# A change to a kernel

A Trainium2 kernel in raw Bass. Each change is traced through the code before it is run; then its result is given, and at the end why.

## The inputs

The reference program's inputs, by name, type and shape:

~~~text
L0_attn_a_u: float32 [16, 256, 128]
L0_attn_a_A_log: float32 [64]
L0_attn_a_D: float32 [128]
L0_attn_a_C_re: float32 [128, 64]
L0_attn_a_C_im: float32 [128, 64]
L0_attn_a_log_dt: float32 [128]
L0_attn_b_W_attn: float32 [768, 128]
L0_attn_b_W_proj: float32 [128, 512]
L0_ffn_Wg: float32 [128, 8]
L0_ffn_bg: float32 [8]
L0_ffn_W1: float32 [8, 128, 256]
L0_ffn_b1: float32 [8, 256]
L0_ffn_W2: float32 [8, 256, 128]
L0_ffn_b2: float32 [8, 128]
~~~

## The kernel

This version passes the check below. Parts that the changes do not touch are left out, as marked.

~~~python
import math
from contextlib import ExitStack
from dataclasses import dataclass
import numpy as np
import concourse.bass as bass
from concourse import mybir
F32 = mybir.dt.float32
F16 = mybir.dt.float16
U32 = mybir.dt.uint32
I32 = mybir.dt.int32
ALU = mybir.AluOpType
ACT = mybir.ActivationFunctionType
AX_X = mybir.AxisListType.X
P = 128
BATCH, SEQ, D = 16, 256, 128
HALVES = SEQ // P
TILES = BATCH * HALVES
STATES = 64
EXPERTS, HIDDEN = 8, 256
HBLK = HIDDEN // P
HEADS, SETS = 16, 4
HD = D // HEADS
EPS = 1e-5
FREQ = 2 * SEQ
BANK = 512
QUARTER = 64
QUARTERS = SEQ // QUARTER
GROUPS = D // 4
# ... lines 29 to 31 left out
CONV_TILES = CONV_BATCHES * HALVES
FFN_TILES = 4
FFN_CHUNKS = TILES // FFN_TILES
CH = FFN_TILES * P
# ... lines 36 to 51 stand in the diff
WSCALE = 64.0
WG_SCALE = 1024.0
W_MIN, W_MAX, B1_MAX = 2.0 ** -3, 2.0 ** 7, 2.0 ** 13
B2_SCALE = 4.0
# ... lines 56 to 60 left out
ROWS = 2 * LANES * HD
def dft_constants():
# ... lines 63 to 67 left out
    cos_last = cos[:P].copy()
# ... lines 69 to 72 left out
    sin_packed = sin.copy()
# ... lines 74 to 78 left out
    def by_sample(m):
        return np.ascontiguousarray(m.T.reshape(HALVES, P, m.shape[0]).transpose(1, 0, 2)).astype(np.float32)
# ... lines 81 to 98 left out
def build_in(nc, dr, out, ctx):
    def sb(name, shape, dt=F32, of=ctx):
        return of.enter_context(nc.sbuf_tensor(name, shape, dt))
    def sem(name):
        return ctx.enter_context(nc.semaphore(name))
    psum = ctx.enter_context(nc.psum_tensor("psum", [P, 8 * BANK], F32))
    def bank(n):
        return psum[:, n * BANK:(n + 1) * BANK]
# ... lines 107 to 115 left out
    normed = sb("normed", [P, TILES, D])
# ... lines 117 to 121 left out
    eye = sb("eye", [P, P])
# ... lines 123 to 128 left out
    w2 = sb("w2_parts", [P, 2, EXPERTS * HBLK, D], F16)
    b2, b2_parts = sb("b2", [EXPERTS, D]), sb("b2_parts", [COMB_ROWS, CH], F16)
    eye_half = sb("eye_half", [P, P], F16)
    wqkv = sb("wqkv", [P, (SETS + 2) * D])
    wqkv_parts = sb("wqkv_parts", [P, 2, SETS + 2, D], F16)
    wproj = sb("wproj", [P, SETS, D])
# ... lines 135 to 142 left out
    with ExitStack() as own:
        w1_whole = sb("w1_whole", [P, EXPERTS, HIDDEN], of=own)
        w2_whole = sb("w2_whole", [P, EXPERTS * HBLK, D], of=own)
        b2_whole = sb("b2_whole", [COMB_ROWS, CH], of=own)
        tap_cols = sb("tap_in", [P, 2 * 2 * GROUPS + QUARTER + 1], of=own)
        skip_d = sb("skip_d", [1, D], of=own)
        folded = sb("folded", [P, 2, 2, BANK], of=own)
# ... lines 150 to 156 left out
        tap_rows = sb("tap_rows", [P, GROUPS // LANES, 2 * QUARTER], of=own)
        ktap = sb("ktap", [P, HALVES, D], of=own)
        khat = sb("khat", [P, 5, D], of=own)
        prod = sb("prod", [P, 2, 4, BANK], of=own)
        yhat = sb("yhat", [P, 2, 4, BANK], of=own)
    with ExitStack() as own:
        at_x = sb("at_x", [P, 2, 2, SEQ], F16, of=own)
# ... lines 164 to 179 stand in the diff
    with ExitStack() as own:
        hidden_whole = sb("hidden_whole", [P, HRING, HBLK, CH], of=own)
        gen_w1 = sb("gen_w1", [P, EXPERTS, HIDDEN], of=own)
        gen_w2 = sb("gen_w2", [P, EXPERTS * HBLK, D], of=own)
    with ExitStack() as own:
        gen_xt = sb("gen_xt", [P, SEQ], of=own)
        gen_qk = sb("gen_qk", [P, SETS + 1, SEQ], of=own)
        gen_v = sb("gen_v", [P, HALVES, D], of=own)
        q_h, k_h = sb("gen_q_head", [HD, SETS, SEQ], of=own), sb("gen_k_head", [HD, SEQ], of=own)
        v_h = sb("gen_v_head", [P, HALVES, HD], of=own)
# ... lines 190 to 195 left out
        o_h = sb("gen_out", [P, SETS * HALVES, HD], of=own)
        gen_tok, gen_rows = sb("gen_out_tokens", [P, SETS * D], of=own), sb("gen_out_rows", [P, SETS * P], of=own)
    BH = BATCH * HEADS
    kept_x = nc.dram_tensor("kept_x", [P, TILES, D], F32, kind="Internal").ap()
    scratch = nc.dram_tensor("qk_parts", [2, ROWS, QUADS, SETS + 2, SEQ], F16, kind="Internal").ap()
    dq = nc.dram_tensor("gen_q", [BH, SETS, HD, SEQ], F32, kind="Internal").ap()
    dk = nc.dram_tensor("gen_k", [BH, HD, SEQ], F32, kind="Internal").ap()
    dv = nc.dram_tensor("gen_v_rows", [BH, SEQ, HD], F32, kind="Internal").ap()
    do = nc.dram_tensor("gen_o", [BH, SETS, SEQ, HD], F32, kind="Internal").ap()
# ... lines 205 to 208 left out
    s_cols, s_small, s_forward, s_taps, s_inverse, s_w1, s_w2, s_expw, s_attw = (sem(n) for n in (
        "landed_tap_cols", "landed_small", "landed_forward", "landed_taps", "landed_inverse", "landed_w1", "landed_w2",
        "landed_expert_rows", "landed_attn_weights"))
    s_x = [sem(f"landed_x{i}") for i in range(CONV_CHUNKS)]
    s_kept, s_stored = sem("kept_x_stored"), sem("out_stored")
# ... lines 214 to 221 left out
    def new_norm(tag):
        return Norm(*(sem(f"{tag}_{n}") for n in ("bn_stats", "bn_aggr", "var_eps", "rstd", "normed")))
    conv_norm, expert_norm, mixed_norm = new_norm("conv"), new_norm("expert"), new_norm("mixed")
    half_ready = sem("minus_half_set")
    dt_ready, z_ready, leaped, weight_zeroed, weight_ready, gridded, gridded_too, powered, tapped = (sem(n) for n in (
        "neg_a_dt", "z_ready", "leaped", "weight_zeroed", "weight_ready", "gridded", "gridded_by_gpsimd", "powered",
        "tapped"))
    ktap_copied, khat_up, khat_copied = sem("ktap_copied"), sem("khat_up"), sem("khat_copied")
    ktap_moved, skip_added = sem("ktap_moved"), sem("skip_added")
    rows_first, rows_second, taps_turned = sem("first_tap_rows"), sem("second_tap_rows"), sem("taps_turned")
    scaled, high_cut, w1_low, w2_low, qkv_low = (sem(n) for n in (
        "weights_scaled", "high_cut", "w1_low_cut", "w2_low_cut", "qkv_low_cut"))
    wg_high, wg_cut, logits_begun = sem("wg_high_cut"), sem("wg_cut"), sem("logits_begun")
    b2_scaled, b2_high, b2_cut = sem("b2_scaled"), sem("b2_high_cut"), sem("b2_cut")
    transformed, multiplied, combined, inverted, conv_out = (sem(n) for n in (
        "transformed", "multiplied", "combined", "inverted", "conv_out"))
    conv_negated, offset_ready, mean_negated, route_offset, conv_normed, fold_first, summed_up, differed = (sem(n) for n in (
        "conv_mean_negated", "offset_ready", "mean_negated", "route_offset", "conv_normed_by_scalar", "first_folded", "fold_sums", "fold_differences"))
    xt_up, xt_copied, xt_high, xt_low, logit_up, routed, gap_exp = (sem(n) for n in (
        "xt_up", "xt_copied", "xt_high", "xt_low", "logits_up", "routed", "gap_exp"))
    combt_up, combt_copied, base_up, based = (sem(n) for n in ("comb_t_up", "comb_t_copied", "base_up", "based"))
    last_down, last_accum = sem("last_expert_down"), sem("last_expert_accumulated")
    hid_up, relued, low_first, low_second, down_up, accum = (sem(n) for n in (
        "hidden_up", "relued", "low_first_half", "low_second_half", "down_up", "accumulated"))
    STEPS = 13
    STACK = 2 * 2 * LANES * 16
    ranged, range_up, counted, count_up, judged = (sem(n) for n in (
        "weight_ranged", "weight_range_up", "counted", "count_up", "judged"))
    zeroed, at_up, at_high, at_low, qkv_up, hi_done, lo_done, v_up, v_copied = (sem(n) for n in (
# ... lines 251 to 258 stand in the diff
    g_pe, g_act, g_dve, g_dma = (sem(n) for n in ("gen_tensor", "gen_scalar", "gen_vector", "gen_dma"))
    l_in, l_p, l_v, l_t, l_a, l_out = (sem(n) for n in (
        "loop_loads", "loop_tensor", "loop_vector", "loop_inverse", "loop_scalar", "loop_stores"))
    IN, PEN, VN, AN, OUTN = 16 * (2 + HALVES), 3, 5, 2, 16 * SETS
# ... lines 263 to 272 left out
    first = Experts(0, False, stream, mixed, hidden_first, hidden_parts_first, w1, w2)
# ... lines 274 to 292 left out
    def vector_norm_tiles(e, norm, i, x, t0, n):
        e.wait_ge(norm.rstd, i + 1)
        for t in range(t0, t0 + n):
            last = e.tensor_scalar(normed[:, t, :], x[:, t, :], meanvar[:, t, 0:1], rstd[:, t:t + 1],
# ... lines 297 to 301 left out
        tiles = range(ch * CONV_TILES, (ch + 1) * CONV_TILES)
# ... lines 303 to 313 left out
    def gpsimd_conv_offset(e, ch):
        tiles = slice(ch * CONV_TILES, (ch + 1) * CONV_TILES)
        e.tensor_scalar(offset[:, tiles], meanvar[:, tiles, 0], -1.0, None, ALU.mult).then_inc(conv_negated, 1)
        e.wait_ge(conv_norm.rstd, ch + 1)
        e.wait_ge(conv_negated, ch + 1)
        e.tensor_tensor(offset[:, tiles], offset[:, tiles], rstd[:, tiles], ALU.mult).then_inc(offset_ready, 1)
# ... lines 320 to 332 left out
    def vector_fold_first(e):
        wait_to_fold(e, 0)
        fold(e, 0, 0, ALU.add).then_inc(fold_first, 1)
        fold(e, 0, 1, ALU.subtract).then_inc(fold_first, 1)
# ... lines 337 to 339 left out
    def vector_fold(e, ch):
        wait_to_fold(e, ch)
        fold(e, ch, 1, ALU.subtract).then_inc(differed, 1)
    def sync_loads(e):
# ... lines 344 to 348 left out
        e.dma_start(eye[:], dr["c_eye"]).then_inc(s_small, 16)
# ... lines 350 to 366 left out
        e.dma_start(wproj[:], dr["w_proj_rows"]).then_inc(s_attw, 16)
# ... lines 368 to 373 left out
    def scalar_taps(e):
        e.wait_ge(s_cols, 16)
        e.activation(neg_a[:], tap_cols[:, 4 * GROUPS + QUARTER:], ACT.Exp)
        e.activation(dt[:], log_dt, ACT.Exp).then_inc(dt_ready, 1)
# ... lines 378 to 381 left out
        for i, (lo, hi) in enumerate(GRIDS):
            if i + 1 == len(GRIDS):
                e.wait_ge(tapped, 1)
                e.copy(tap_rows[:, 0:LANES, :].rearrange("p g l -> p (g l)"), bank(6)).then_inc(rows_first, 1)
            e.wait_ge(gridded, i + 1)
            piece = powers[:, lo:hi, :].rearrange("p n l -> p (n l)")
            e.activation(piece, piece, ACT.Exp).then_inc(powered, 1)
# ... lines 389 to 393 left out
        for i, (lo, hi) in enumerate(((0, 4), (4, 5))):
            e.wait_ge(khat_up, i + 1)
            e.copy(khat[:, lo:hi, :], bank(7 - i)[:, 0:(hi - lo) * P]).then_inc(khat_copied, 1)
    def ktap_move(s, r):
        turned = psum[QUARTER * s:QUARTER * (s + 1), 4 * BANK:6 * BANK]
# ... lines 399 to 408 left out
    def vector_taps(e):
        e.wait_ge(dt_ready, 1)
        e.tensor_scalar(z[:], dt[:], neg_a[:, 0:1], -1.0, ALU.mult, ALU.mult).then_inc(z_ready, 1)
# ... lines 412 to 415 left out
        for j in range(2):
            rows = slice(j * STATES, (j + 1) * STATES)
# ... lines 418 to 425 left out
        e.tensor_copy(tap_rows[:, LANES:, :].rearrange("p g l -> p (g l)"), bank(7)).then_inc(rows_second, 1)
# ... lines 427 to 436 left out
    def tensor_taps(e):
        e.wait_ge(weight_ready, 1)
        for g in range(GROUPS):
# ... lines 440 to 442 left out
            lane, at = g % LANES, g // LANES * 2 * QUARTER
# ... lines 444 to 449 left out
        for half, landed in enumerate((rows_first, rows_second)):
# ... lines 451 to 468 left out
    def scalar_scale(e, whole, source, landed, count):
        e.wait_ge(landed, count)
        e.mul(whole, source, WSCALE).then_inc(scaled, 1)
    def scalar_cut(e, i, whole):
        e.wait_ge(scaled, i + 1)
        e.copy(CUTS[i][1][0], whole).then_inc(high_cut, 1)
    def scalar_conv(e):
# ... lines 476 to 485 left out
        e.mul(wg_parts[:, 0:EXPERTS], wg[:], WG_SCALE).then_inc(wg_high, 1)
        e.mul(b2_whole[:], b2_whole[:], B2_SCALE).then_inc(b2_scaled, 1)
        e.wait_ge(b2_scaled, 1)
        e.copy(b2_parts[:], b2_whole[:]).then_inc(b2_high, 1)
# ... lines 490 to 492 left out
    def gpsimd_cut_biases(e):
        low = slice(COMB, 2 * COMB)
        e.wait_ge(b2_high, 1)
        e.tensor_tensor(b2_parts[low, :], b2_whole[low, :], b2_parts[low, :], ALU.subtract).then_inc(b2_cut, 1)
    def vector_cut_routing(e):
        e.wait_ge(wg_high, 1)
        e.scalar_tensor_tensor(out=wg_parts[:, EXPERTS:], in0=wg[:], scalar=WG_SCALE, in1=wg_parts[:, 0:EXPERTS],
                               op0=ALU.mult, op1=ALU.subtract).then_inc(wg_cut, 1)
    def gpsimd_low_weights(e, i, n):
        flat, (high, low) = CUTS[i]
        share = flat.shape[1] // CONV_CHUNKS
        cols = slice(n * share, (n + 1) * share)
# ... lines 505 to 532 left out
    def gpsimd_combine(e, ch, f):
# ... lines 534 to 537 left out
        e.tensor_tensor(yhat[:, s, f, :], prod[:, f, 0, :], prod[:, f, 1, :], ALU.subtract).then_inc(combined, 1)
# ... lines 539 to 541 left out
    def tensor_inverse(e, ch):
# ... lines 543 to 545 left out
        for h in range(HALVES):
            if ch:
                e.wait_ge(conv_out, HALVES * (ch - 1) + h + 1)
            if ch in APART:
                blocks = ((0, 0), (1, 1)) if h == 0 else ((2, 2), (3, 3))
            else:
                blocks = ((0, 0), (1, 1), (2 + 2 * h, 2), (3 + 2 * h, 3))
# ... lines 553 to 584 left out
        tiles = slice(ch * FFN_TILES, (ch + 1) * FFN_TILES)
# ... lines 586 to 615 left out
    def scalar_xt(e, m, ch):
# ... lines 617 to 620 left out
        e.copy(xt[:, s, :], bank(6)).then_inc(xt_copied, 1)
        if not m.whole:
            e.copy(xt_parts[:, s, 0, :], bank(6)).then_inc(xt_high, 1)
    def gpsimd_xt_low(e, m, ch):
        s = ch % 2
        e.wait_ge(xt_high, m.at + ch + 1)
        e.tensor_tensor(xt_parts[:, s, 1, :], xt[:, s, :], xt_parts[:, s, 0, :], ALU.subtract).then_inc(xt_low, 1)
    def logits_whole(m, ch):
        return m.whole or ch == 1 or (m is first and ch == 0)
    def tensor_logits(e, m, ch):
# ... lines 631 to 639 left out
        for i in range(FFN_TILES):
# ... lines 641 to 644 left out
            else:
                to = bias_bank(m, ch)[:, 2 * i * EXPERTS:2 * (i + 1) * EXPERTS]
# ... lines 647 to 649 left out
    def vector_top(e, m, ch):
# ... lines 651 to 656 left out
        else:
# ... lines 658 to 661 left out
            e.scalar_tensor_tensor(out=logits[:, s], in0=made[:, :, 1], scalar=1.0 / WG_SCALE, in1=logits[:, s],
                                   op0=ALU.mult, op1=ALU.add).then_inc(routed, 1)
# ... lines 664 to 671 left out
        e.tensor_tensor(gap[:, s, :], top[:, s, :, 1], top[:, s, :, 0], ALU.subtract).then_inc(routed, 1)
    def scalar_gap(e, m, ch):
        n, s = m.at + ch, ch % 2
        e.wait_ge(routed, STEPS * n + 4)
        e.activation(gap[:, s, :], gap[:, s, :], ACT.Exp).then_inc(gap_exp, 1)
    def vector_pick(e, m, ch):
        n, s = m.at + ch, ch % 2
        at = STEPS * n
# ... lines 680 to 685 left out
        e.tensor_tensor(wpair[:, s, 1, :], wpair[:, s, 0, :], gap[:, s, :], ALU.mult).then_inc(routed, 1)
# ... lines 687 to 690 left out
    def vector_comb(e, m, ch):
        n, s = m.at + ch, ch % 2
        at = STEPS * n
# ... lines 694 to 700 left out
        if n >= 2:
            e.wait_ge(accum, EXPERTS * (n - 1))
# ... lines 703 to 707 left out
        e.tensor_scalar(comb_y[:, s], comb[:, s], 1.0 if m.whole else 1.0 / WSCALE, None, ALU.mult).then_inc(routed, 1)
        e.wait_ge(routed, at + 11)
        e.tensor_tensor(comb_parts[:, s, 2, :], whole, comb_parts[:, s, 0, :], ALU.subtract).then_inc(routed, 1)
# ... lines 711 to 725 left out
    def scalar_comb_t(e, m, ch):
# ... lines 727 to 730 left out
        if m.whole:
            e.copy(comb_t[:, s, :], bank(6)[0:EXPERTS, :]).then_inc(combt_copied, 1)
        else:
            e.copy(comb_rows[:, s, :], bank(6)[0:COMB_ROWS, 0:P]).then_inc(combt_copied, 1)
# ... lines 735 to 745 left out
    def vector_base(e, m, ch):
# ... lines 747 to 749 left out
        e.scalar_tensor_tensor(out=m.y[:, t0:t0 + FFN_TILES, :], in0=bias_bank(m, ch).rearrange("p (t m) -> p t m", m=D),
                               scalar=1.0 if m.whole else 1.0 / B2_SCALE, in1=m.x[:, t0:t0 + FFN_TILES, :],
                               op0=ALU.mult, op1=ALU.add).then_inc(based, 1)
    def tensor_up(e, m, ch, ex):
# ... lines 754 to 759 left out
        for k in range(HBLK):
# ... lines 761 to 763 left out
            cols = slice(k * P, (k + 1) * P)
            if m.whole:
                e.matmul(bank(u % 4), m.w1[:, ex, cols], xt[:, s, :], start=True, stop=True).then_inc(hid_up, 1)
# ... lines 767 to 771 left out
    def scalar_relu(e, m, ch, ex):
        i = (m.at + ch) * EXPERTS + ex
        r = i % HRING
        scale = 1.0 if m.whole else 1.0 / WSCALE
# ... lines 776 to 785 left out
    def vector_low(e, m, ch, ex):
# ... lines 787 to 789 left out
        e.tensor_tensor(m.hidden_parts[:, r, 1, 0, :], m.hidden[:, r, 0, :], m.hidden_parts[:, r, 0, 0, :],
                        ALU.subtract).then_inc(low_first, 1)
    def gpsimd_low(e, m, ch, ex):
# ... lines 793 to 795 left out
        e.tensor_tensor(m.hidden_parts[:, r, 1, 1, :], m.hidden[:, r, 1, :], m.hidden_parts[:, r, 0, 1, :],
                        ALU.subtract).then_inc(low_second, 1)
# ... lines 798 to 806 left out
    def tensor_down(e, m, ch, ex):
# ... lines 808 to 819 left out
        if i >= 2 and not is_last(m, ch, ex):
            e.wait_ge(accum, i - 1)
# ... lines 822 to 832 left out
    def vector_accumulate(e, m, ch, ex):
# ... lines 834 to 838 left out
        else:
            e.wait_ge(accum, i)
# ... lines 841 to 850 left out
        last.then_inc(accum, 1)
# ... lines 852 to 855 left out
    def vector_mixed_stats(e, ch):
        e.wait_ge(accum, EXPERTS * (ch + 1))
# ... lines 858 to 868 left out
    def vector_range(e, step):
# ... lines 870 to 884 left out
        elif step == EXPERTS + 2:
            e.wait_ge(ranged, EXPERTS + 2)
            e.wait_ge(counted, 3)
            e.tensor_scalar(within[:], extents[:], W_MIN * WSCALE, None, ALU.is_ge).then_inc(ranged, 1)
            e.wait_ge(ranged, EXPERTS + 3)
            e.scalar_tensor_tensor(out=within[:, 4:5], in0=extents[:, 4:5], scalar=W_MAX * WSCALE, in1=within[:, 4:5],
                                   op0=ALU.is_le, op1=ALU.mult)
            e.scalar_tensor_tensor(out=within[:, 0:3], in0=extents[:, 0:3], scalar=W_MAX * WSCALE, in1=within[:, 0:3],
                                   op0=ALU.is_le, op1=ALU.mult)
# ... lines 894 to 898 left out
    def tensor_range(e):
        e.wait_ge(based, 2 * FFN_CHUNKS)
        e.wait_ge(ranged, EXPERTS + 1)
        for n in range(4):
            last = e.transpose(bank(7)[0:1, n * P:(n + 1) * P], extent[:, n:n + 1], eye[:])
        last.then_inc(range_up, 1)
    def at_bank(b):
        return 7 if b == 0 else 6
    def tensor_at_x(e, b):
        e.wait_ge(mixed_norm.out, HALVES * b // FFN_TILES + 1)
        if b == 0:
            e.wait_ge(based, FFN_CHUNKS - 1)
        elif b == 2:
# ... lines 912 to 930 stand in the diff
    def qkv_sets(j):
        return range(2 * j, min(2 * j + 2, SETS + 1))
    def tensor_qk(e, b, j):
# ... lines 934 to 944 left out
        to = bank(qkv_bank(b, j))
        for n, g in enumerate(qkv_sets(j)):
            for i, (w_part, x_part) in enumerate(PRODUCTS):
                last = e.matmul(to[:, n * SEQ:(n + 1) * SEQ], wqkv_parts[:, w_part, g, :], at_x[:, b % 2, x_part, :],
                                start=(i == 0), stop=(i == len(PRODUCTS) - 1))
        last.then_inc(qkv_up, 1)
    def qk_places(b, j, part):
        if j < 2:
            return parts[:, b % 2, part, 2 * j:2 * j + 2, :]
        blocks = parts[:, b % 2].rearrange("p h g t -> p (h g) t")
        at = (KEYS, SETS + 2 + SWAPPED) if part == 0 else (SWAPPED, SETS + 2 + KEYS)
        return blocks[:, at[0]:at[1] + 1:at[1] - at[0], :]
# ... lines 957 to 960 left out
    def scalar_qk_high(e, b, j):
        e.wait_ge(qkv_up, 3 * b + j + 1)
        e.mul(qk_places(b, j, 0), qk_source(b, j), 1.0 / WSCALE).then_inc(hi_done, 1)
    def vector_qk_high(e, b, j):
# ... lines 965 to 967 left out
        e.tensor_scalar(qk_places(b, j, 0), qk_source(b, j), 1.0 / WSCALE, None, ALU.mult).then_inc(hi_done, 1)
    def vector_qk_low(e, b, j):
        e.wait_ge(hi_done, 3 * b + j + 1)
        high = qk_places(b, j, 0) if j < 2 else parts[:, b % 2, 0, KEYS:KEYS + 1, :].to_broadcast([P, 2, SEQ])
        e.scalar_tensor_tensor(out=qk_places(b, j, 1), in0=qk_source(b, j), scalar=1.0 / WSCALE, in1=high, op0=ALU.mult,
                               op1=ALU.subtract).then_inc(lo_done, 1)
    def sync_stack(e, b):
# ... lines 975 to 978 left out
        for c in range(QUADS):
            e.dma_start(scratch[s].rearrange("(p h) c g t -> p h c (g t)", h=2)[:, :, c],
                        parts[c * SLOT:(c + 1) * SLOT, s].rearrange("p h g t -> p h (g t)")).then_inc(s_parts[s], 16)
        e.wait_ge(s_parts[s], 64 * (b // 2 + 1))
        if b >= 2:
            e.wait_ge(scored, STEPS_B * (b - 1))
        for lane in range(LANES):
            rows = scratch[s, 2 * HD * lane:2 * HD * (lane + 1)]
            for twice in range(2):
                at = slice(SLOT * lane + 2 * HD * twice, SLOT * lane + 2 * HD * (twice + 1))
                e.dma_start(qstack[at, s].rearrange("p c g t -> p c (g t)"),
                            rows[:, :, 0:SETS, :].rearrange("p c g t -> p c (g t)")).then_inc(s_stack[s], 16)
                e.dma_start(kstack[at, s], rows[:, :, KEYS + twice, :]).then_inc(s_stack[s], 16)
    def tensor_v(e, b):
        s = b % 2
        if b == 0:
            e.wait_ge(combt_copied, FFN_CHUNKS)
        elif b + 1 < BATCH:
# ... lines 997 to 1020 stand in the diff
        b, c, t = step_of(n)
        s, to = b % 2, psum[:, TILE * (n % 2):TILE * (n % 2 + 1)]
        if n >= 2:
            e.wait_ge(exped, n - 1)
        elif n == 1:
            e.wait_ge(relued, HBLK * EXPERTS * FFN_CHUNKS)
            e.wait_ge(accum, EXPERTS * FFN_CHUNKS - LAG)
        else:
# ... lines 1029 to 1111 stand in the diff
            e.scalar_tensor_tensor(out=in_bounds[:], in0=rd, scalar=RDEN_MAX, in1=in_bounds[:], op0=ALU.is_le,
                                   op1=ALU.mult).then_inc(in_count, 1)
        else:
            e.scalar_tensor_tensor(out=in_bounds[:], in0=rd, scalar=RDEN_MIN, in1=in_bounds[:], op0=ALU.is_ge,
                                   op1=ALU.mult).then_inc(in_count, 1)
    def project_bank(b):
        return bank(6) if b + 1 < BATCH else bank(7)
    def tensor_project(e, b, h):
# ... lines 1120 to 1122 left out
        elif b + 3 == BATCH and h == 0:
            e.wait_ge(v_copied, BATCH - 1)
        elif b + 3 == BATCH:
            e.wait_ge(attn_done, HALVES * b + 1)
        elif b + 2 == BATCH and h == 0:
            e.wait_ge(routed, STEPS * FFN_CHUNKS + 1)
        elif b + 2 == BATCH:
            e.wait_ge(attn_done, HALVES * b + 1)
# ... lines 1131 to 1137 stand in the diff
        tile = HALVES * b + h
        e.wait_ge(projected, tile + 1 if b + 1 < BATCH else HALVES * (b + 1))
        if b == 0:
            e.wait_ge(s_kept, 16 * CONV_CHUNKS)
        e.tensor_tensor(stream[:, tile, :], project_bank(b)[:, h * P:(h + 1) * P], mixed[:, tile, :], ALU.add)\
# ... lines 1143 to 1150 left out
    def tensor_count(e):
        e.wait_ge(combt_copied, 2 * FFN_CHUNKS)
        e.wait_ge(counted, 1)
        e.transpose(bank(6)[0:1, 0:P], good[:, 1:2], eye[:])
        e.wait_ge(ranged, EXPERTS + 1)
        e.transpose(bank(6)[0:1, P:2 * P], extent[:, 4:5], eye[:]).then_inc(count_up, 1)
# ... lines 1157 to 1360 left out
                    elif ex in (2, 3, 4):
                        vector_qk_low(e, 1, ex - 2)
        for due in TAIL:
            vector_accumulate(e, first, *due)
# ... lines 1365 to 1372 stand in the diff
        for ch in range(FFN_CHUNKS):
            for ex in range(EXPERTS):
                gpsimd_low(e, first, ch, ex)
                if ch == 0 and ex in WEIGHTS_BESIDE:
# ... lines 1377 to 1380 left out
                if ch + 1 < FFN_CHUNKS:
                    gpsimd_route(e, first, ch + 1, routing_step(ch + 1, ex))
                if ch in (1, 2) and ex == 3:
                    gpsimd_mixed_rstd(e, ch - 1)
# ... lines 1385 to 1397 stand in the diff
                    tensor_up(e, second, ch, ex)
                if (ch, ex) == (0, 0):
                    e.wait_ge(attn_done, HALVES * (BATCH - 1))
                    tensor_comb_t(e, second, 0)
# ... lines 1402 to 1419 left out
    def scalar_second(e):
        e.wait_ge(scored, LAST)
# ... lines 1422 to 1428 left out
    def vector_second(e):
        for ch in range(FFN_CHUNKS):
            for ex in range(EXPERTS):
                vector_low(e, second, ch, ex)
                if (ch, ex) == (0, 0):
                    vector_turn(e, LAST // 4 - 1)
# ... lines 1435 to 1473 left out
    def sync_store_last(e):
        for t in range(0, FFN_TILES, FFN_TILES // 2):
            if t == 0:
                e.wait_ge(last_accum, FFN_TILES // 2)
            else:
                e.wait_ge(accum, 2 * EXPERTS * FFN_CHUNKS)
            at = slice(TILES - FFN_TILES + t, TILES - FFN_TILES // 2 + t)
            e.dma_start(out_tiles[:, at, :], mixed[:, at, :]).then_inc(s_stored, 16)
    def sync_store(e, m, ch, stored_of):
        t0 = ch * FFN_TILES
        e.wait_ge(accum, EXPERTS * (m.at + ch + 1))
        e.dma_start(out_tiles[:, t0:t0 + FFN_TILES, :], mixed[:, t0:t0 + FFN_TILES, :]).then_inc(stored_of, 16)
    LAST = BATCH * STEPS_B
    STARTS = [divmod(n, STEPS_B) for n in range(LAST)]
    def tensor_beside(e, b, at):
# ... lines 1489 to 1496 left out
        if b + 1 == BATCH:
            if at == 0:
                e.wait_ge(v_copied, BATCH)
# ... lines 1500 to 1503 left out
                tensor_project(e, b - 1, at // 10)
    def tensor_attention(e):
        for n in range(LAST):
# ... lines 1507 to 1516 stand in the diff
                e.wait_ge(down_up, EXPERTS * FFN_CHUNKS)
            scalar_exp(e, n)
            if n == LAST - STEPS_B:
                scalar_xt(e, second, 0)
            elif n == LAST - STEPS_B + 6:
# ... lines 1522 to 1533 left out
        if b and at in (6 if b + 1 < BATCH else 9, 10):
# ... lines 1535 to 1558 left out
    def vector_attention(e):
        for n in range(LAST):
# ... lines 1561 to 1563 left out
    def gpsimd_attention(e):
        for n in range(LAST):
            b, at = STARTS[n]
            if at == 3 and b % 2 == 0 and b // 2 + 2 < FFN_CHUNKS:
                gpsimd_mixed_rstd(e, b // 2 + 2)
            if at == 3 and b % 2 and b >= 3:
                gpsimd_route_rstd(e, second, (b - 3) // 2)
# ... lines 1571 to 1576 stand in the diff
    def tensor_general_experts(e, m, weights_landed):
        e.wait_ge(g_weights, weights_landed)
        for ch in range(FFN_CHUNKS):
            tensor_xt(e, m, ch)
# ... lines 1581 to 1593 left out
    def vector_general_experts(e, m):
        for ch in range(FFN_CHUNKS):
# ... lines 1596 to 1602 left out
            if m is gen_first:
                e.wait_ge(accum, EXPERTS * (m.at + ch + 1))
# ... lines 1605 to 1611 left out
    def sync_general(e):
# ... lines 1613 to 1615 left out
        e.wait_ge(accum, GEN)
        e.wait_ge(mixed_norm.out, 2 * FFN_CHUNKS)
        e.dma_start(gen_masked[:], dr["c_masked"]).then_inc(g_dma, 16)
        for b in range(BATCH):
            heads = slice(b * HEADS, (b + 1) * HEADS)
            e.wait_ge(g_act, 2 * (b + 1))
            for g in range(SETS):
                e.dma_start(dq[heads, g], gen_qk[:, g, :]).then_inc(g_dma, 16)
            e.dma_start(dk[heads], gen_qk[:, SETS, :]).then_inc(g_dma, 16)
            for h in range(HALVES):
                e.dma_start(dv[heads, h * P:(h + 1) * P, :].rearrange("n t d -> t n d"),
                            gen_v[:, h, :].rearrange("t (n d) -> t n d", d=HD)).then_inc(g_dma, 16)
# ... lines 1628 to 1641 left out
        for t in range(TILES):
# ... lines 1643 to 1645 left out
            for n in range(HEADS):
                e.dma_start(
                    gen_tok[:].rearrange("p (g l c d) -> p g l c d", g=SETS, l=LANES, d=HD)[:, :, n % LANES, n // LANES, :],
                    do[b * HEADS + n, :, h * P:(h + 1) * P, :].rearrange("g t d -> t g d")).then_inc(g_dma, 16)
# ... lines 1650 to 1655 left out
    def tensor_general(e):
        tensor_general_experts(e, gen_first, 32)
        e.wait_ge(accum, GEN)
# ... lines 1659 to 1697 left out
        for t in range(TILES):
            e.wait_ge(g_dma, 16 + WROTE * BATCH + 16 * HEADS * (t + 1))
# ... lines 1700 to 1709 left out
    def scalar_general(e):
        scalar_general_experts(e, gen_first)
        e.wait_ge(accum, GEN)
        for b in range(BATCH):
            e.wait_ge(g_pe, 2 * b + 1)
            e.copy(gen_xt[:], psum[:, 0:SEQ]).then_inc(g_act, 1)
# ... lines 1716 to 1724 left out
        with e.Fori(0, BH) as i:
# ... lines 1726 to 1731 left out
            e.copy(turned_w[:].rearrange("p g n -> p (g n)"), psum[:, SETS * BANK:2 * SETS * BANK]).then_inc(l_a, 1)
        for t in range(TILES):
            e.wait_ge(g_pe, 2 * BATCH + 2 * t + 1)
            e.copy(gen_rows[:], psum[:, 0:SETS * P]).then_inc(g_act, 1)
        e.wait_ge(g_dve, TILES)
        scalar_general_experts(e, gen_second)
    def vector_general(e):
# ... lines 1739 to 1741 left out
        with e.Fori(0, BH) as i:
# ... lines 1743 to 1750 left out
            e.tensor_scalar(shift[:], peak[:], -SCALE, None, ALU.mult).then_inc(l_v, 1)
# ... lines 1752 to 1754 left out
            e.tensor_tensor(weights[:], weights[:], inv_total[:].rearrange("p (n a) -> p n a", a=1).to_broadcast(
                [P, SETS * HALVES, SEQ]), ALU.mult).then_inc(l_v, 1)
            e.wait_ge(l_p, i * PEN + 3)
            e.tensor_copy(o_h[:], psum[:, 0:SETS * HALVES * HD].rearrange("p (n d) -> p n d", d=HD)).then_inc(l_v, 1)
        for t in range(TILES):
            e.wait_ge(g_pe, 2 * BATCH + 2 * t + 2)
            e.tensor_tensor(stream[:, t, :], psum[:, BANK:BANK + D], mixed[:, t, :], ALU.add).then_inc(g_dve, 1)
# ... lines 1762 to 1769 left out
    def unless_good(e, body, found):
        e.wait_ge(accum, MAIN)
# ... lines 1772 to 1824 left out
def kernel(**inputs):
# ... lines 1826 to 1845 left out
    blocks = np.zeros((3, FFN_TILES, EXPERTS, FFN_TILES, D), np.float32)
# ... lines 1847 to 1858 left out
~~~

## The check

Each version is built for the chip and then run in the instruction-level simulator with its race detector on. The run must end, and the outputs must be finite and agree with the reference within bounds. A version can fail by a data race, a semaphore race, a deadlock, NaN or inf, wrong values, a read of memory that it has not written, or a refusal by the build. The simulator fills memory that was never written with NaN and refuses most reads of bytes that still belong to an earlier tile.

## Change 1, to the kernel above

~~~diff
--- before.py
+++ after.py
@@ -36,16 +36,19 @@
 QUADS, LANES = 4, 4
 SLOT = 32
 SCALE = 1.0 / math.sqrt(HD)
-PAIRS = SETS // 2
 TILE = 3 * BANK
-BOTH = None
-STEPS_Q = (((0, 0, 0), (1, 0, 0), (2, 1, BOTH)),
-           ((2, 0, 0), (3, 0, 0), (0, 1, BOTH)),
-           ((1, 1, BOTH), (3, 1, BOTH), (0, 0, 1)),
-           ((1, 0, 1), (2, 0, 1), (3, 0, 1)))
-SUMS_Q = ((0, 0, 1), (1, 0, 2), (1, 1, 2), (0, 1, 3))
+EARLY, LATE, ACROSS = range(3)
+BLK = P // 2
+STEPS_Q = (((EARLY, 0, 0), (EARLY, 1, BANK), (LATE, 2, 2 * BANK)),
+           ((EARLY, 2, 0), (EARLY, 3, BANK), (LATE, 1, 2 * BANK)),
+           ((ACROSS, 0, 0), (ACROSS, 1, BANK), (LATE, 3, 2 * BANK)),
+           ((ACROSS, 2, 0), (ACROSS, 3, BANK), (LATE, 0, 2 * BANK)))
+COLS = 2 * BANK + SETS * BLK
+SUMS_Q = (EARLY, ACROSS, LATE)
 STEPS_B = 4 * QUADS
-PROBS = 7
+SUMS_B = len(SUMS_Q) * QUADS
+MASKS_Q = 3
+PROBS = 8
 KEYS, SWAPPED = SETS, SETS + 1
 RDEN_MIN, RDEN_MAX = 1e-15, 1e25
 MASKED = -1e38
@@ -164,16 +167,16 @@
         parts = sb("parts", [P, 2, 2, SETS + 2, SEQ], F16, of=own)
         qstack = sb("qstack", [P, 2, QUADS, SETS, SEQ], F16, of=own)
         kstack = sb("kstack", [P, 2, QUADS, SEQ], F16, of=own)
-        vstack = sb("vstack", [P, 2, HALVES, 2 * HD + HEADS * SLOT], of=own)
+        vstack = sb("vstack", [P, 2, 3, HEADS, HALVES, 2 * HD], of=own)
         with ExitStack() as inner:
             sb("prob_first_steps", [P, 2, TILE], of=inner)
             hidden_first = sb("hidden_first", [P, HRING, HBLK, CH], of=inner)
             hidden_parts_first = sb("hidden_parts_first", [P, HRING, 2, HBLK, CH], F16, of=inner)
         prob = sb("prob", [P, PROBS, TILE], of=own)
         o_tok = sb("o_tok", [P, 2, BANK], of=own)
-        o_norm = sb("o_norm", [P, PAIRS, 2 * 2 * LANES, SLOT], of=own)
+        o_norm = sb("o_norm", [P, HALVES, 2 * 2 * LANES, SLOT], of=own)
         rden = sb("rden", [P, 2, QUADS, 2 * 2 * LANES, 2], of=own)
-        o_rows = sb("o_rows", [P, PAIRS, HALVES, 2, P], of=own)
+        o_rows = sb("o_rows", [P, HALVES, SETS, P], of=own)
     with ExitStack() as own:
         hidden_second = sb("hidden_second", [P, HRING, HBLK, CH], of=own)
         hidden_parts_second = sb("hidden_parts_second", [P, HRING, 2, HBLK, CH], F16, of=own)
@@ -251,8 +254,8 @@
         "v_zeroed", "at_x_up", "at_x_high", "at_x_low", "qkv_up", "qk_high", "qk_low", "v_up", "v_copied"))
     s_parts = [sem(f"parts_stored{i}") for i in range(2)]
     s_stack = [sem(f"stack_landed{i}") for i in range(2)]
-    scored, exped, masked, weighed = (sem(n) for n in (
-        "scored", "exped", "masked", "weighed"))
+    scored, exped, half_masked, masked, weighed = (sem(n) for n in (
+        "scored", "exped", "second_half_masked", "masked", "weighed"))
     turned, inverted_den, o_normed, rows_up, in_count, projected, attn_done = (sem(n) for n in (
         "out_turned", "den_inverted", "out_normed", "rows_turned", "range_counted", "projected", "attn_done"))
     g_stream, g_weights = sem("gen_stream_landed"), sem("gen_weights_landed")
@@ -912,19 +915,21 @@
             e.wait_ge(accum, EXPERTS * FFN_CHUNKS - 1)
         else:
             e.wait_ge(v_copied, max(1, b - 1))
-        for h in range(HALVES):
-            last = e.transpose(bank(at_bank(b))[:, h * P:(h + 1) * P], normed[:, HALVES * b + h, :], eye[:])
+        for at, h in ((0, 1), (P, 1), (P + BLK, 0)):
+            last = e.transpose(bank(at_bank(b))[:, at:at + P], normed[:, HALVES * b + h, :], eye[:])
         last.then_inc(at_up, 1)
+    def at_source(b):
+        return bank(at_bank(b))[:, BLK:BLK + SEQ]
     def scalar_at_x_high(e, b):
         e.wait_ge(at_up, b + 1)
-        e.copy(at_x[:, b % 2, 0, :], bank(at_bank(b))[:, 0:SEQ]).then_inc(at_high, 1)
+        e.copy(at_x[:, b % 2, 0, :], at_source(b)).then_inc(at_high, 1)
     def vector_at_x_high(e, b):
         e.wait_ge(at_up, b + 1)
         e.wait_ge(v_up, b - 1)
-        e.tensor_copy(at_x[:, b % 2, 0, :], bank(at_bank(b))[:, 0:SEQ]).then_inc(at_high, 1)
+        e.tensor_copy(at_x[:, b % 2, 0, :], at_source(b)).then_inc(at_high, 1)
     def vector_at_x_low(e, b):
         e.wait_ge(at_high, b + 1)
-        e.tensor_tensor(at_x[:, b % 2, 1, :], bank(at_bank(b))[:, 0:SEQ], at_x[:, b % 2, 0, :], ALU.subtract)\
+        e.tensor_tensor(at_x[:, b % 2, 1, :], at_source(b), at_x[:, b % 2, 0, :], ALU.subtract)\
          .then_inc(at_low, 1)
     def qkv_bank(b, j):
         return (6, 7, 6)[j] if b == 0 else 6
@@ -997,24 +1002,35 @@
             e.wait_ge(lo_done, 3 * (b + 2))
         else:
             e.wait_ge(attn_done, HALVES * (BATCH - 2))
-        for h in range(HALVES):
+        places = [(slice(0, P), P, ACROSS)]
+        places += [(slice(BLK * half, BLK * (half + 1)), P * half + BLK * kind, kind) for kind in (EARLY, LATE)
+                   for half in range(HALVES)]
+        for rows, first_token, kind in places:
             for i, (w_part, x_part) in enumerate(PRODUCTS):
-                last = e.matmul(bank(6)[:, h * P:(h + 1) * P], at_x[:, s, x_part, h * P:(h + 1) * P],
+                last = e.matmul(bank(6)[rows, kind * P:(kind + 1) * P],
+                                at_x[:, s, x_part, first_token:first_token + rows.stop - rows.start],
                                 wqkv_parts[:, w_part, SETS + 1, :], start=(i == 0), stop=(i == len(PRODUCTS) - 1))
         last.then_inc(v_up, 1)
-    def v_places(b):
-        return vstack[:, b % 2, :, 2 * HD:].rearrange("p h (n r) -> p h n r", r=SLOT)[:, :, :, 0:HD]
-    def v_source():
-        return bank(6)[:, 0:HALVES * D].rearrange("p (h n d) -> p h n d", n=HEADS, d=HD)
+    def v_moves(b):
+        source = bank(6)[:, 0:3 * D].rearrange("p (k n d) -> p k n d", n=HEADS, d=HD)
+        places = vstack[:, b % 2, :, :, :, 0:HD]
+        for half in range(HALVES):
+            rows = slice(BLK * half, BLK * (half + 1))
+            yield places[rows, 0:2, :, half], source[rows, 0:2]
+        yield places[:, ACROSS, :, 0], source[:, ACROSS]
     def scalar_v_first(e):
         e.wait_ge(v_up, 1)
-        e.wait_ge(zeroed, 3)
-        e.mul(v_places(0), v_source(), 1.0 / WSCALE).then_inc(v_copied, 1)
+        e.wait_ge(zeroed, 4)
+        for place, source in v_moves(0):
+            last = e.mul(place, source, 1.0 / WSCALE)
+        last.then_inc(v_copied, 1)
     def vector_v(e, b):
         e.wait_ge(v_up, b + 1)
         if b >= 2:
-            e.wait_ge(weighed, STEPS_B * (b - 1))
-        e.tensor_scalar(v_places(b), v_source(), 1.0 / WSCALE, None, ALU.mult).then_inc(v_copied, 1)
+            e.wait_ge(weighed, SUMS_B * (b - 1))
+        for place, source in v_moves(b):
+            last = e.tensor_scalar(place, source, 1.0 / WSCALE, None, ALU.mult)
+        last.then_inc(v_copied, 1)
     def step_of(n):
         return n // STEPS_B, n // 4 % QUADS, n % 4
     def tensor_scores(e, n):
@@ -1029,83 +1045,103 @@
             e.wait_ge(relued, HBLK * EXPERTS * FFN_CHUNKS - 1)
         if n % STEPS_B == 0:
             e.wait_ge(s_stack[s], STACK * (b // 2 + 1))
-        for i, (lane, keys, pair) in enumerate(STEPS_Q[t]):
+        for kind, lane, col in STEPS_Q[t]:
             at = slice(SLOT * lane, SLOT * (lane + 1))
-            if keys == 0:
-                queries = qstack[at, s, c, 2 * pair:2 * pair + 2, :].rearrange("p g (h q) -> p h g q", q=P)
-            else:
-                queries = qstack[at, s, c, :, P:SEQ]
-            last = e.matmul(to[:, i * BANK:(i + 1) * BANK], kstack[at, s, c, keys * P:(keys + 1) * P], queries, start=True,
-                            stop=True)
+            queries = qstack[at, s, c].rearrange("p g (h l q) -> p h l g q", h=HALVES, q=BLK)
+            if kind == ACROSS:
+                last = e.matmul(to[:, col:col + BANK], kstack[at, s, c, P:2 * P], queries[:, 0], start=True, stop=True)
+                continue
+            for half in range(HALVES):
+                rows = slice(BLK * half, BLK * (half + 1))
+                key = P * half + BLK * kind
+                if kind == EARLY:
+                    moving, place = queries[:, half], to[rows, col:col + BANK]
+                else:
+                    moving, place = queries[:, half, 1], to[rows, col:col + SETS * BLK]
+                last = e.matmul(place, kstack[at, s, c, key:key + BLK], moving, start=True, stop=True)
         last.then_inc(scored, 1)
     def scalar_exp(e, n):
         if n >= PROBS:
-            q, t = divmod(n - PROBS, 4)
-            e.wait_ge(weighed, 4 * q + (3 if t < 2 else 4))
+            e.wait_ge(weighed, len(SUMS_Q) * ((n - PROBS) // 4 + 1))
         e.wait_ge(scored, n + 1)
-        e.activation(prob[:, n % PROBS, :], psum[:, TILE * (n % 2):TILE * (n % 2 + 1)], ACT.Exp, scale=SCALE)\
+        e.activation(prob[:, n % PROBS, 0:COLS], psum[:, TILE * (n % 2):TILE * (n % 2) + COLS], ACT.Exp, scale=SCALE)\
          .then_inc(exped, 1)
-    def gpsimd_masked(e, kept, second_keys):
-        sign = -1 if second_keys else 1
-        return e.affine_select(kept, kept, [[0, kept.shape[1]], [0, 2], [sign, P]], ALU.is_ge, 0.0, base=0,
-                               channel_multiplier=-sign)
+    def gpsimd_masked(e, kept, half):
+        sign = 1 if half else -1
+        return e.affine_select(kept, kept, [[0, n] for n in kept.shape[1:-1]] + [[sign, BLK]], ALU.is_ge, 0.0,
+                               base=BLK * half, channel_multiplier=-sign)
+    def mask_place(m):
+        q, t = divmod(m, MASKS_Q)
+        slot = (4 * q + t) % PROBS
+        if t < 2:
+            return prob[:, slot].rearrange("p (n l g q) -> p n l g q", n=3, l=2, q=BLK)[:, :, 0]
+        return prob[:, slot:slot + 2, 2 * BANK:COLS].rearrange("p n (g q) -> p n g q", q=BLK)
+    def gpsimd_second_half_mask(e, m):
+        q, t = divmod(m, MASKS_Q)
+        e.wait_ge(exped, 4 * q + t + 1 + t // 2)
+        gpsimd_masked(e, mask_place(m), 0).then_inc(half_masked, 1)
+    def gpsimd_first_half_mask(e, m):
+        e.wait_ge(half_masked, m + 1)
+        gpsimd_masked(e, mask_place(m), 1).then_inc(masked, 1)
     def gpsimd_mask(e, n):
-        t = n % 4
-        blocks = prob[:, n % PROBS, :].rearrange("p (n g q) -> p n g q", g=2, q=P)
-        e.wait_ge(exped, n + 1)
-        if t < 2:
-            gpsimd_masked(e, blocks[:, 0:3:2], False)
-            gpsimd_masked(e, blocks[:, 4:6], True).then_inc(masked, 1)
-        elif t == 2:
-            gpsimd_masked(e, blocks[:, 0:4], True)
-            gpsimd_masked(e, blocks[:, 4:5], False).then_inc(masked, 1)
+        q, t = divmod(n, 4)
+        if t != 2:
+            m = MASKS_Q * q + min(t, 2)
+            gpsimd_second_half_mask(e, m)
+            if m:
+                gpsimd_first_half_mask(e, m - 1)
+    def weights_of(q, kind, lane):
+        t, col = next((t, at) for t, held in enumerate(STEPS_Q) for of, head, at in held if (of, head) == (kind, lane))
+        return prob[:, (4 * q + t) % PROBS, col:col + (SETS * BLK if kind == LATE else BANK)]
+    def tensor_weigh(e, q, kind, last_of_quad):
+        b, c = divmod(q, QUADS)
+        if kind == EARLY:
+            if c == 0:
+                e.wait_ge(v_copied, b + 1)
+            if q == 0:
+                e.wait_ge(accum, EXPERTS * FFN_CHUNKS)
+            else:
+                e.wait_ge(turned, q)
+            e.wait_ge(masked, MASKS_Q * q + 2)
+        elif kind == ACROSS:
+            e.wait_ge(exped, 4 * (q + 1))
         else:
-            gpsimd_masked(e, blocks[:, 0:5:2], False).then_inc(masked, 1)
-    def weights_of(n, lane, keys, pair):
-        t, i = next((t, i) for t, banks in enumerate(STEPS_Q) for i, held in enumerate(banks)
-                    if held[:2] == (lane, keys) and held[2] in (pair, BOTH))
-        ring = prob[:, (n + t) % PROBS, i * BANK:(i + 1) * BANK]
-        return ring if keys == 0 else ring[:, pair * SEQ:(pair + 1) * SEQ]
-    def tensor_weigh(e, n):
-        b, c, t = step_of(n)
-        keys, pair, needs = SUMS_Q[t]
-        if n % STEPS_B == 0:
-            e.wait_ge(v_copied, b + 1)
-        if n == 0:
-            e.wait_ge(accum, EXPERTS * FFN_CHUNKS)
-        elif t == 0:
-            e.wait_ge(turned, n // 4)
-        e.wait_ge(masked, n - t + needs + 1)
-        to = bank(7) if keys == 0 else bank(7)[:, SEQ:2 * SEQ]
+            e.wait_ge(masked, MASKS_Q * (q + 1))
+        to = bank(7)[:, SETS * BLK:BANK] if kind == LATE else bank(7)
         for lane in range(LANES):
-            first = SLOT * (c * LANES + lane) + 2 * HD * (1 - pair)
-            last = e.matmul(to[SLOT * lane:SLOT * (lane + 1)], vstack[:, b % 2, keys, first:first + SLOT],
-                            weights_of(n - t, lane, keys, pair), start=(t == 0), stop=(t == 3))
+            last = e.matmul(to[SLOT * lane:SLOT * (lane + 1)],
+                            vstack[:, b % 2, kind, c * LANES + lane].rearrange("p h r -> p (h r)"),
+                            weights_of(q, kind, lane), start=(kind == EARLY), stop=last_of_quad)
         last.then_inc(weighed, 1)
     def vector_turn(e, t):
         b, c, _ = step_of(4 * t)
         r = t % 2
-        e.wait_ge(weighed, 4 * (t + 1))
-        e.transpose(o_tok[:, r, :], bank(7)).then_inc(turned, 1)
-        heads = o_tok[:, r, :].rearrange("p (n i r) -> p n i r", i=PAIRS, r=2 * HD)
+        e.wait_ge(weighed, len(SUMS_Q) * (t + 1))
+        by_token = bank(7).rearrange("p (l g t) -> p g l t", l=2, t=BLK)
+        e.transpose(o_tok[:, r, :].rearrange("p (g l t) -> p g l t", l=2, t=BLK), by_token).then_inc(turned, 1)
+        heads = o_tok[:, r, :].rearrange("p (n i r) -> p n i r", i=HALVES, r=2 * HD)
         e.wait_ge(turned, t + 1)
         e.reciprocal(rden[:, b % 2, c], heads[:, :, :, HD]).then_inc(inverted_den, 1)
         e.wait_ge(inverted_den, t + 1)
         e.tensor_tensor(o_norm[:, :, :, HD * c:HD * (c + 1)].rearrange("p i n d -> p n i d"),
                         heads[:, :, :, 0:HD],
                         rden[:, b % 2, c].rearrange("p n (i a) -> p n i a", a=1).to_broadcast(
-                            [P, 2 * 2 * LANES, PAIRS, HD]),
+                            [P, 2 * 2 * LANES, HALVES, HD]),
                         ALU.mult).then_inc(o_normed, 1)
     def vector_rows(e, b):
         e.wait_ge(o_normed, QUADS * (b + 1))
         if b:
             e.wait_ge(projected, HALVES * b)
-        e.transpose(o_rows[:].rearrange("p a h k t -> p (a h k t)"), o_norm[:].rearrange("p a n r -> p (a n r)"))\
+        blocks = o_norm[:, 0].rearrange("p (g l n) r -> p g l (n r)", g=SETS, l=2)
+        rows = o_rows[:, 0].rearrange("p g (l t) -> p g l t", l=2)
+        for late in range(2):
+            e.transpose(rows[:, :, 1 - late], blocks[:, :, late])
+        e.transpose(o_rows[:, 1].rearrange("p g t -> p (g t)"), o_norm[:, 1].rearrange("p n r -> p (n r)"))\
          .then_inc(rows_up, 1)
     def vector_bounds(e, b, upper):
         rd = rden[:, b % 2].rearrange("p g n i -> p (g n i)")
         if b == 0 and not upper:
-            e.wait_ge(zeroed, 3)
+            e.wait_ge(zeroed, 4)
         else:
             e.wait_ge(in_count, 2 * b + upper)
         if upper:
@@ -1131,7 +1167,7 @@
         else:
             e.wait_ge(turned, BATCH * QUADS)
         for g in range(SETS):
-            last = e.matmul(project_bank(b)[:, h * P:(h + 1) * P], o_rows[:, g // 2, h, g % 2, :], wproj[:, g, :],
+            last = e.matmul(project_bank(b)[:, h * P:(h + 1) * P], o_rows[:, 1 - h, g, :], wproj[:, g, :],
                             start=(g == 0), stop=(g == SETS - 1))
         last.then_inc(projected, 1)
     def vector_attended(e, b, h):
@@ -1365,8 +1401,10 @@
     def gpsimd_clear(e):
         e.memset(vstack[:], 0.0).then_inc(zeroed, 1)
         e.wait_ge(zeroed, 1)
-        ones = vstack[:, :, :, 2 * HD:].rearrange("p s h (n r) -> p s h n r", r=SLOT)
-        e.memset(ones[:, :, :, :, HD:HD + 1], 1.0).then_inc(zeroed, 1)
+        e.memset(vstack[:, :, ACROSS, :, 0, HD:HD + 1], 1.0)
+        for half in range(HALVES):
+            e.memset(vstack[BLK * half:BLK * (half + 1), :, 0:2, :, half, HD:HD + 1], 1.0).then_inc(zeroed, 1)
+            e.wait_ge(zeroed, 2 + half)
         e.memset(in_bounds[:], 1.0).then_inc(zeroed, 1)
     WEIGHTS_BESIDE = {0: (0, 2), 1: (1, 1), 2: (0, 3), 3: (1, 2), 4: (1, 3)}
     def gpsimd_first(e):
@@ -1385,13 +1423,12 @@
                 if ch == 1 and ex >= EXPERTS - CONV_CHUNKS:
                     gpsimd_low_weights(e, 2, ex - (EXPERTS - CONV_CHUNKS))
     def tensor_second(e):
-        tensor_weigh(e, LAST - 4)
-        tensor_weigh(e, LAST - 3)
+        tensor_weigh(e, LAST // 4 - 1, EARLY, False)
+        tensor_weigh(e, LAST // 4 - 1, LATE, False)
         e.wait_ge(exped, LAST)
         tensor_up(e, second, 0, 0)
-        tensor_weigh(e, LAST - 2)
+        tensor_weigh(e, LAST // 4 - 1, ACROSS, True)
         tensor_up(e, second, 0, 1)
-        tensor_weigh(e, LAST - 1)
         for ch in range(FFN_CHUNKS):
             for ex in range(EXPERTS):
                 if ch or ex >= 2:
@@ -1507,10 +1544,9 @@
             if n > 2:
                 tensor_scores(e, n)
             tensor_beside(e, *STARTS[n])
-            if n >= 4:
-                at = n - n % 4 - 4
-                for i in ((), (0,), (1, 2), (3,))[n % 4]:
-                    tensor_weigh(e, at + i)
+            if n >= 4 and n % 4:
+                kind = SUMS_Q[n % 4 - 1]
+                tensor_weigh(e, n // 4 - 1, kind, kind == SUMS_Q[-1])
     def scalar_attention(e):
         for n in range(LAST):
             if n == 2:
@@ -1571,6 +1607,7 @@
             if n == LAST - STEPS_B + 1:
                 gpsimd_xt_low(e, second, 0)
             gpsimd_mask(e, n)
+        gpsimd_first_half_mask(e, MASKS_Q * QUADS * BATCH - 1)
     MAIN = 2 * FFN_CHUNKS * EXPERTS
     GEN = 3 * FFN_CHUNKS * EXPERTS
     WROTE = 16 * (SETS + 1 + HALVES)
~~~

### Trace

1. The hunks in order.
 - Constants: `STEPS_Q` becomes (kind, lane, column); `COLS` = 1024 + 256 = 1280; `SUMS_B` = 12; `PROBS` 7 to 8.
 - Buffers: `vstack` becomes [P,2,3,16,2,16]; `o_rows` is reshaped.
 - New semaphore `half_masked`.
 - `tensor_at_x`: three overlapping transposes into bank 6 or 7, read at columns 64:320.
 - `tensor_v`, `v_moves`: bank 6, columns 0:384, placed by kind; `zeroed` now counts to 4.
 - Scores, exp, masks and weighing: banks 0-5, the `prob` ring, bank 7; `weighed` counts 3 per quad.
 - `vector_turn`, `vector_rows`, `tensor_project`: new block orders.
 - `gpsimd_clear`, `tensor_second`, the attention loops: new calls and counts.

2. Token order in `at_x`. The transposes put h=1 at columns 0:128, h=1 at 128:256, then h=0 at 192:320. Columns 64:320 then hold h=1 positions 64..127, h=1 positions 0..63, and h=0 positions 0..127. Do overlapping writes race? All three are TensorE writes, which land in issue order by the Trainium skill's PSUM page, and `at_up` sits on the last.

3. Is that order causal? EARLY for half 0 has keys at h=1 positions 64..127 and serves both query blocks, which looks backward. The removed mask answers it: `sign = -1 if second_keys else 1` kept p >= q for the second keys, so h=1 holds its tokens in reverse. Positions 64..127 are therefore the earlier tokens 128..191. EARLY serves l=0 (its diagonal) and l=1; LATE serves only l=1; ACROSS (columns 128:256, tokens 0..127) serves all of half 0. Half 1 is in natural order with the same scheme. Every causal pair is covered once.

4. Score matmuls. Step 0 uses lanes 0, 1, 2 in three separate banks; the other steps use 2,3,1, then 0,1,3, then 2,3,0. No two row tiles share a bank within a step. The half pair writes rows 0:64 and 64:128 from the same row tile, and different column tiles may share a bank. `start=True` clears only the written quadrants. Exp reads 0:1280, and LATE fills exactly 1024:1280 on both halves, so nothing unwritten is read.

5. Masks. For t<2, 1536 = 3·2·4·64 with l=0 gives columns 0:256, 512:768 and 1024:1280: two EARLY diagonals and one LATE block. For t=2, slot is (4q+2) % 8 = 2 or 6, so `slot:slot + 2` stays inside eight. Half 0 keeps p - q >= 0, always true for p >= 64; half 1 keeps 64 - p + q >= 0, always true for p < 64. Each leaves the other half alone. Both use GpSimd on SBUF.

6. Mask counts. n=0 issues second-half mask 0; n=1 issues mask 1 and first-half 0; n=3 waits `exped` 4, issues mask 2 and first-half 1, making `masked` 2. n=4 waits `exped` 5 and completes `masked` 3. The added final call is m = 3·4·16 - 1 = 191, making 192. Each first-half mask waits `half_masked` m+1, which orders it after its partner.

7. Ring and deadlock. `scalar_exp` at n=8 waits `weighed` 3·(0+1), all of quad 0. TensorE weighs quad 0 at n=5 (EARLY, `masked` 2), n=6 (ACROSS, `exped` 4) and n=7 (LATE, `masked` 3). `masked` 3 needs `exped` 5, and exp of n=4 needs no weighing. For a middle quad q, exp of 4q+4 waits 3q, met by LATE of q-1 at 4q+3, before the scores of 4q+4. At the end, LATE of quad 63 waits 192, met by the extra call. No cycle is found. LATE waits for every mask of its quad, so slot reuse also follows the masks. ACROSS waits for no mask, but the t=2 mask touches only columns 1024:1280 of those slots.

8. V placement. ACROSS takes `at_x` columns 128:256, matching key columns `P:2 * P`. EARLY and LATE put each half on its own 64 partitions, and `places[rows, 0:2, :, half]` puts them in that half's 16 columns. The stationary tile is 32 wide: rows 0..15 of a lane receive half 0, rows 16..31 half 1; zeros fill the rest. Groups in bank 6 run one after another, so a later `start` does not break an open one. Reuse waits `SUMS_B * (b - 1)`, which covers every sum of batch b-2.

9. The clear. `zeroed` goes 1, 2, 3 for the memset and two halves, then 4 with `in_bounds`; both printed consumers wait 4. The ACROSS ones carry no increment. Could they be unfinished at 4? Each Q7 core serves its own 16 partitions and finishes its share before the next instruction, and the half memsets then cover those partitions with increments 2 and 3. It follows the base memset through the wait for 1.

10. Weighing in bank 7. EARLY starts all 512 columns, LATE adds at 256:512, which is l=1, ACROSS adds all. In the main loop the last stop covers half the columns. Does that leave 0:256 unfinished? By the PSUM page `last_mm` acts like flag 0, and the hardware allows a synchronised read inside a group; `weighed` orders the read. Whether the builder objects is not shown.

11. Turning out. Bank 7 (l g t) is read as (g l t); 64 is two 32-blocks, so `o_tok` has 16 blocks n = (g, l, T), each with i and 16 values. The denominator is at offset `HD` = 8, where the ones were set. `vector_rows` swaps l for i=0, restoring h=1 positions 0..127, and leaves i=1 natural. `o_rows[:, 1 - h, g, :]` then gives each tile its own half. All shapes agree: [P,4,64] to [P,4,64]. Only the last transpose carries `rows_up`, on a FIFO engine.

12. Space and aliasing. `vstack` grows 8448 to 12288 bytes and `prob` by 6144, about 10 KB per partition. The fixed buffers are partly left out, so the total cannot be formed. `prob_first_steps` still lies under the first two slots, and later slots wait `down_up` at n=2. The call site of `gpsimd_clear` against conv buffers is not printed. `hidden_second` precedes or meets `vstack` at an unchanged start.

13. Removed waits: the old per-step `masked` and `weighed` counts are all replaced. `tensor_second` runs EARLY, LATE, up, ACROSS with stop; `vector_turn` waits 3·64 and all three come without depending on that turn.

14. Weighing: no fault follows from the printed lines. The riskiest new access is the reuse of `prob` slots while delayed masks are pending, closed by `e.wait_ge(weighed, len(SUMS_Q) * ((n - PROBS) // 4 + 1))` after LATE's `e.wait_ge(masked, MASKS_Q * (q + 1))`. Remaining doubt lies in space and the permuted transpose operands. The forecast is a pass.

Verdict before the run: it passes the check (chance of passing: 75 in 100).

### Result

The version passed the check. It also gave the right result on a Trainium2 chip.

## Why change 1 passed

A near version failed with a data race:

~~~text
PsumBankConflict: PSUM bank conflict (core 0): PE WRITE(psum) and the earlier PE WRITE(psum) both use PSUM bank 2, partitions 0-31, and nothing orders them: the earlier instruction is PE instruction #2176 and engine PE is only synchronized with PE instructions through #2119. PSUM collision: two Tensor Engine matmuls from different row tiles (stationary operands at SBUF partitions 32 and 96, tiling mode 32x64) write the same PSUM bank quadrant (partitions 0-63 and 0-63) without ordering. The PE array runs different row tiles of one tiling mode concurrently; on trn2 this is NRT error 1004 (PSUM_COLLISION) at 4 or more fp32 columns per matmul and silently wrong sums at 1-2 columns.
[cut]
~~~

From that version to this one (the hunks that bear on the fault; 2 others are left out):

~~~diff
--- before.py
+++ after.py
@@ -41,8 +41,8 @@
 BLK = P // 2
 STEPS_Q = (((EARLY, 0, 0), (EARLY, 1, BANK), (LATE, 2, 2 * BANK)),
-           ((EARLY, 2, 0), (EARLY, 3, BANK), (LATE, 0, 2 * BANK)),
-           ((ACROSS, 0, 0), (ACROSS, 2, BANK), (LATE, 1, 2 * BANK), (LATE, 3, 2 * BANK + SETS * BLK)),
-           ((ACROSS, 1, 0), (ACROSS, 3, BANK)))
-COLS_Q = (2 * BANK + SETS * BLK, 2 * BANK + SETS * BLK, 3 * BANK, 2 * BANK)
+           ((EARLY, 2, 0), (EARLY, 3, BANK), (LATE, 1, 2 * BANK)),
+           ((ACROSS, 0, 0), (ACROSS, 1, BANK), (LATE, 3, 2 * BANK)),
+           ((ACROSS, 2, 0), (ACROSS, 3, BANK), (LATE, 0, 2 * BANK)))
+COLS = 2 * BANK + SETS * BLK
 SUMS_Q = (EARLY, ACROSS, LATE)
 STEPS_B = 4 * QUADS
@@ -1074,11 +1073,11 @@
     def mask_place(m):
         q, t = divmod(m, MASKS_Q)
-        held = prob[:, (4 * q + t) % PROBS]
+        slot = (4 * q + t) % PROBS
         if t < 2:
-            return held.rearrange("p (n l g q) -> p n l g q", n=3, l=2, q=BLK)[:, :, 0]
-        return held[:, 2 * BANK:3 * BANK].rearrange("p (g q) -> p g q", q=BLK)
+            return prob[:, slot].rearrange("p (n l g q) -> p n l g q", n=3, l=2, q=BLK)[:, :, 0]
+        return prob[:, slot:slot + 2, 2 * BANK:COLS].rearrange("p n (g q) -> p n g q", q=BLK)
     def gpsimd_second_half_mask(e, m):
         q, t = divmod(m, MASKS_Q)
-        e.wait_ge(exped, 4 * q + t + 1)
+        e.wait_ge(exped, 4 * q + t + 1 + t // 2)
         gpsimd_masked(e, mask_place(m), 0).then_inc(half_masked, 1)
     def gpsimd_first_half_mask(e, m):
~~~

The place most exposed was the packing of score matmuls into banks. Here every step gives each bank to one lane: the third step reads `((ACROSS, 0, 0), (ACROSS, 1, BANK), (LATE, 3, 2 * BANK))`, so lanes 0, 1 and 3 each have their own bank. The near version's third step held `(LATE, 1, 2 * BANK), (LATE, 3, 2 * BANK + SETS * BLK)`. For that step n is even, so 2 * BANK is bank 2. Lanes 1 and 3 put the stationary keys at SBUF partitions 32 and 96, and their half-0 blocks both write partitions 0-63. Bank, start partitions and rows all match the message.

The rule comes from the PSUM page of the Trainium skill and from the message: different row tiles of one tiling mode may not write one bank quadrant at once, and disjoint columns do not help. The half pair within one LATE or EARLY entry shares a row tile and uses different column tiles, which is allowed. Across steps the same three banks return at n + 2, and `e.wait_ge(exped, n - 1)` orders that. Moving one LATE block to each step forces the mask for both to span `prob[:, slot:slot + 2, 2 * BANK:COLS]` and to wait one more exp, through `t // 2`.

The trace in hindsight. Step 4 decided it: three lanes in three banks, and column tiles sharing a bank only within one row tile. It did not check reuse of a bank two steps later, which the `exped` wait closes.

Step 9 is false where it says "Each Q7 core serves its own 16 partitions" for all these memsets. Cores count from the operand's start, so the memset at partition 64 uses cores 0-3, while cores 4-7 wrote the ACROSS ones there. What holds is that each core works in order and an instruction completes only when all eight cores signal, so increment 2 already covers the ACROSS memset.

Step 12 rested on left-out sizes for space and `hidden_second`. The result settles space, step 10's stop doubt and the permuted transposes.

To carry over. When small matmuls are repacked into PSUM banks, list for each bank the SBUF start partition of every stationary operand written there with no wait between; two different row tiles of one tiling mode on one quadrant collide even at disjoint columns.
